# A change to a kernel

A Trainium2 kernel in raw Bass. Each change is traced through the code before it is run; then its result is given, and at the end why.

## The inputs

From the reference program:

~~~python
kernel_name = 'mk_flamingo_gated_d1_seqx_r4_47a221'
~~~

The reference program's inputs, by name, type and shape:

~~~text
x: float32 [8, 512, 256]
ctx_1024: float32 [8, 512, 256]
mask_Bx1x1xS2_ff0: float32 [8, 1, 1, 512]
g_xattn: float32 [1]
g_ffn: float32 [1]
L0_xattn_cq_w: float32 [256, 256]
L0_xattn_cq_b: float32 [256]
L0_xattn_ck_w: float32 [256, 256]
L0_xattn_ck_b: float32 [256]
L0_xattn_cv_w: float32 [256, 256]
L0_xattn_cv_b: float32 [256]
L0_xattn_co_w: float32 [256, 256]
L0_xattn_co_b: float32 [256]
L0_xattn_co_g: float32 [256]
L0_xattn_co_be: float32 [256]
L0_xattn_sq_w: float32 [256, 256]
L0_xattn_sq_b: float32 [256]
L0_xattn_sk_w: float32 [256, 256]
L0_xattn_sk_b: float32 [256]
L0_xattn_sv_w: float32 [256, 256]
L0_xattn_sv_b: float32 [256]
L0_xattn_so_w: float32 [256, 256]
L0_xattn_so_b: float32 [256]
L0_xattn_so_g: float32 [256]
L0_xattn_so_be: float32 [256]
L0_xattn_fi_w: float32 [256, 1024]
L0_xattn_fi_b: float32 [1024]
L0_xattn_fo_w: float32 [1024, 256]
L0_xattn_fo_b: float32 [256]
L0_xattn_fo_g: float32 [256]
L0_xattn_fo_be: float32 [256]
L0_ffn_rms_weight: float32 [256]
L0_ffn_gate_w: float32 [8, 256]
L0_ffn_w1: float32 [8, 896, 256]
L0_ffn_w2: float32 [8, 256, 896]
L0_ffn_w3: float32 [8, 896, 256]
~~~

## The kernel

This version passes the check below. Parts that the changes do not touch are left out, as marked.

~~~python
import concourse.bass as bass
from concourse import mybir
from contextlib import ExitStack
F32 = mybir.dt.float32
F32R = mybir.dt.float32r
BF16 = mybir.dt.bfloat16
U32 = mybir.dt.uint32
I32 = mybir.dt.int32
ALU = mybir.AluOpType
ACT = mybir.ActivationFunctionType
AX = mybir.AxisListType
P = 128
B, S, D = 8, 512, 256
H, DH = 16, 16
F = 1024
I = 896
NE = 8
QT = S // P
KD = D // P
KF = F // P
NP_ = H // 2
G = 4
NG = H // G
# ... lines 24 to 27 left out
KI = I // P
GT = 2
GR = GT * P
T = B * S
STEPS = (2 * T + NE * (GR - 1)) // GR
CAP = T + GR
# ... lines 34 to 45 left out
                22: [">>in0"], 24: ["tb0"], 26: [">>in1"], 28: ["at2"]}
START_ITEMS = ["in0", "in1", "k0", "q0", "k1", "q1", "v0", "v1", ">in0", ">in1"]
START_MAXIMA = {"v1": range(0, 16), ">in1": range(16, LEAD)}
END_ITEMS = ["at3", "tb1", "o0", "o1"]
STAGED = ("in", "k", "q", "tb")
POOL_ITEMS = [">k0", ">q0", ">>norm", "<tb1", ">k1", ">q1", "<finish", ">>ctx0", ">>in0", "tb0",
              ">>ctx1", ">>in1", ">>resid"]
# ... lines 53 to 58 stand in the diff
    name = name.strip("<>")
    return name[:-1] if name[-1].isdigit() else name
def present(name, before, after, after2):
    if name.startswith("<"):
        return bool(before)
    if name.startswith(">>"):
        if not after2:
# ... lines 66 to 90 left out
def positive(count):
    return not isinstance(count, int) or count > 0
def split_products(hi_l, lo_l, hi_r, lo_r):
    return [(hi_l, hi_r), (hi_l, lo_r), (lo_l, hi_r)]
def attention_phase(nc, ctx, A, scratch):
    sb = lambda name, shape, dt=F32: ctx.enter_context(nc.sbuf_tensor(name, shape, dt))
    sem = lambda name: ctx.enter_context(nc.semaphore(name))
    ident = A["ident"]
    w_hi = sb("w_hi", [P, 8, KD, D], F32R)
    w_lo = sb("w_lo", [P, 8, KD, D], F32R)
    rows = {n: sb("row_" + n, [P, D]) for n in ATTN_ROWS}
    cols = sb("cols", [P, 6 * KD])
    col_of = lambda l, what, mt: cols[:, 6 * l + 2 * what + mt:6 * l + 2 * what + mt + 1]
    K, V, O = 1, 2, 3
# ... lines 105 to 110 left out
    with nc.sbuf_tensor("w_raw", [P, 8, KD, D], F32) as w_raw, \
            nc.sbuf_tensor("v_bias", [P, 2 * KD, P], F32) as v_bias, \
# ... lines 113 to 115 left out
            nc.psum_tensor("folded", [P, 2, D], F32) as folded, \
# ... lines 117 to 124 left out
        def _(sp):
# ... lines 126 to 132 left out
            sp.dma_start(scratch["masks"][0], mask_hi[:, :].bitcast(F32)).then_inc(mask_kept, 16)
            sp.wait_ge(mask_lo_made, 1)
            sp.dma_start(scratch["masks"][1], mask_lo[:, :].bitcast(F32)).then_inc(mask_kept, 16)
# ... lines 136 to 138 left out
        def _(dve):
# ... lines 140 to 165 left out
            for l in range(2):
                name = "cs"[l] + "o_b"
                dve.tensor_tensor(rows[name][:, :], folded[:, l], rows[name][:, :], ALU.add)
        @block.tensor
        def _(pe):
            pe.wait_ge(spread, 2 * KD)
            for l in range(2):
                for k in range(KD):
                    ins = pe.matmul(folded[:, l], v_bias[:, KD * l + k], w_raw[:, 4 * l + O, k],
                                    start=k == 0, stop=k == KD - 1)
            ins.then_inc(fold_mm, 1)
# ... lines 177 to 194 left out
    x_tok = sb("x_tok", [P, KEPT, QT, D])
    ctx_t = sb("ctx_t", [P, KD, S])
    at_tok = sb("at_tok", [P, QT, P])
    sum_tok = sb("sum_tok", [P, QT, D])
# ... lines 199 to 206 left out
    ps = ctx.enter_context(nc.psum_tensor("ps", [P, 8, S], F32))
    SCORE, MAXIMA, OUT, MISC = 0, SCORE_BANKS, SCORE_BANKS + MAX_BANKS, SCORE_BANKS + MAX_BANKS + 1
# ... lines 209 to 264 left out
    with nc.Block() as block:
        @block.sync
        def _(sp):
            def load_x(u, cross, b):
# ... lines 269 to 274 left out
                sp.dma_start(x_tok[:, u % KEPT], A["x"][b] if cross else scratch["x1"][b]) \
# ... lines 276 to 280 left out
            def load_mask(u, par, cross, b):
                if positive(u * 64 - 64):
                    sp.wait_ge(score_mm, u * 64 - 64)
                if positive(u):
                    sp.wait_ge(mask_in, u * 32)
                which = b if cross else B
                src = scratch["masks"][:, which:which + 1, :] if isinstance(which, int) \
                    else scratch["masks"][:, bass.ds(which, 1), :]
# ... lines 289 to 292 left out
            def keep_parts(u, kq, mt):
                sp.wait_ge(qk_lo_made, u * 4 + 2 * mt + kq + 1)
                if positive(u):
                    sp.wait_ge((k_in, q_in)[kq], 96 * 2 * u)
                sp.dma_start(scratch["parts"][kq, mt].rearrange("h p n -> p h n"),
                             parts[:, kq].bitcast(F32)).then_inc((k_out, q_out)[kq], 16)
            def load_stack(u, par, kq, mt):
                sp.wait_ge((k_out, q_out)[kq], 16 * (2 * u + mt + 1))
                if positive(2 * u + mt):
                    sp.wait_ge((k_in, q_in)[kq], 96 * (2 * u + mt))
                for slot, part in enumerate(STACKED[kq]):
                    src = scratch["parts"][kq, mt, part].rearrange("(a h d) n -> h d a n", a=4, h=2)
                    for half in range(2):
                        row = BLOCK * half + DH * slot
# ... lines 307 to 309 left out
            def keep_maxima(u, g):
                sp.wait_ge(nz_turned, u * NG + g + 1)
                if positive(u * NG + g - 1):
                    sp.wait_ge(nm_in, 64 * (u * NG + g - 1))
                sp.dma_start(scratch["maxima"][g % 2], nzt[:, g % 2, :]).then_inc(nm_out, 16)
            def load_maxima(u, par, g):
                sp.wait_ge(nm_out, 16 * (u * NG + g + 1))
                if positive(u * NG + g):
                    sp.wait_ge(nm_in, 64 * (u * NG + g))
                src = scratch["maxima"][g % 2].rearrange("(b z h i t) n -> z h i t b n", b=4, z=4,
# ... lines 320 to 326 left out
            def store(u, cross, b):
                sp.wait_ge(shift_made, u + 1)
                sp.dma_start(scratch["x1" if cross else "x2"][b], sum_tok[:, :, :]) \
# ... lines 330 to 387 left out
        def _(pool):
            def spread_row(name):
                return rows[name][:, :].unsqueeze(1).to_broadcast([P, QT, D])
# ... lines 391 to 401 left out
            def item(name, stage, u, cross, b):
                kind = kind_of(name)
                n = int(name[-1]) if name[-1].isdigit() else 0
                if kind == "ctx":
                    if positive(2 * u):
# ... lines 407 to 409 left out
                elif kind == "in":
                    if positive(2 * u):
# ... lines 412 to 414 left out
                elif kind in ("k", "q"):
                    what = "kq".index(kind)
                    if positive(2 * u + n):
# ... lines 418 to 421 left out
                elif kind == "tb":
                    if positive(2 * u):
# ... lines 424 to 426 left out
                elif kind == "norm":
# ... lines 428 to 432 left out
                elif kind == "resid":
                    pool.wait_ge(tr_in, u * KD + KD)
                    x = x_tok[:, u % KEPT]
                    pool.tensor_tensor(x, x, spread_row("co_b" if cross else "so_b"), ALU.add) \
                        .then_inc(res_made, 1)
                elif kind == "finish":
# ... lines 439 to 448 left out
                    pool.tensor_tensor(sum_tok[:, :, :], sum_tok[:, :, :],
                                       spread_row("co_be" if cross else "so_be"), ALU.add) \
# ... lines 451 to 459 left out
            def period(u, par, now, before, after, after2):
                places = {name: stage for slot in period_banks(before, after, after2)
                          for name, _, stage in slot}
# ... lines 463 to 480 left out
        def _(act):
            held = {}
            def up(ready, done, count, bank, stage, name, u, b, bias=None):
# ... lines 484 to 487 left out
                if bias is None:
                    act.activation(staged[:, stage], ps[:, bank], ACT.Copy).then_inc(done, 1)
                else:
                    act.activation(staged[:, stage], ps[:, bank], ACT.Identity, bias=bias) \
                        .then_inc(done, 1)
            def item(name, bank, stage, u, cross, b, par):
# ... lines 494 to 497 left out
                elif kind == "tb":
                    up(tb_mm, tb_up, u * KD + n + 1, bank, stage, name, u, b)
                elif kind in ("k", "q"):
# ... lines 501 to 503 left out
                elif kind == "v":
                    act.wait_ge(v_mm, u * 2 + n + 1)
                    act.activation(vaug[:, par, 2 * n:2 * n + 2, :, 0:DH],
                                   ps[:, bank].rearrange("p (t h d) -> p t h d", t=2, d=DH),
                                   ACT.Copy).then_inc(v_made, 1)
# ... lines 509 to 515 left out
            def outputs(u, g):
                act.wait_ge(pv_mm, u * (NG * QT) + QT * g + QT)
                act.activation(ev[:, :], ps[:, OUT], ACT.Copy).then_inc(ev_made, 1)
# ... lines 519 to 523 left out
            def period(u, par, now, before, after, after2):
                banks = period_banks(before, after, after2)
                last = [(in_lo_made, (u + 2) * KD)] if after else []
                held.update({n: list(last) for n in range(STAGES)})
                late = []
                for s in range(SLOTS):
                    for half in range(2):
                        e = 2 * s + half
                        act.wait_ge(score_mm, u * 64 + e + 1)
                        if positive(u * (NG * QT) + (e - 8) // 4 + 1):
                            act.wait_ge(pv_mm, u * (NG * QT) + (e - 8) // 4 + 1)
                        act.activation(probs[:, e % 8], ps[:, score_bank(e, par)], ACT.Exp,
# ... lines 536 to 551 left out
        def _(dve):
            def item(name, bank, u, cross, b, par):
                kind, n = kind_of(name), int(name[-1])
                bank += MISC
                if kind == "at":
                    dve.wait_ge(at_tr, u * NG + n + 1)
                    src = ps[:, bank].rearrange("p (q j d) -> p q j d", q=QT, j=G)
                    if positive(u * NG + n):
# ... lines 560 to 567 left out
                elif kind == "o":
                    dve.wait_ge(o_mm, u * 2 + n + 1)
                    if n == 0:
                        dve.wait_ge(res_made, u + 1)
                        if positive(u):
                            dve.wait_ge(stored, u * 16)
                    dve.tensor_tensor(sum_tok[:, 2 * n:2 * n + 2],
                                      ps[:, bank].rearrange("p (t d) -> p t d", t=2),
                                      x_tok[:, u % KEPT, 2 * n:2 * n + 2], ALU.add) \
# ... lines 577 to 579 left out
            def gather(n, s_stats, s_aggr, s_var, count):
# ... lines 581 to 585 left out
                dve.tensor_scalar(var_eps[:, n], mv[:, n, :, 1], LN_EPS, None, ALU.add) \
                    .then_inc(s_var, 1)
            def x_moments(step, u, b):
                if step == 0:
                    dve.wait_ge(x_in, u * 16 + 16)
                    if positive(b):
# ... lines 592 to 594 left out
                else:
                    if positive(b):
# ... lines 597 to 609 left out
            def reduce_max(u, m, par):
                g, i, qt, half = max_place(m)
                if m % 16 == 0 and positive(u * NG + g - 1):
                    dve.wait_ge(nz_made, u * NG + g - 1)
                dve.wait_ge(max_mm, u * 64 + m + 1)
                dve.tensor_reduce(nraw[:, g % 2, qt, half, i:i + 1], ps[:, max_bank(m, par)], AX.X,
# ... lines 616 to 647 left out
            def period(u, par, now, before, after, after2):
                banks = period_banks(before, after, after2)
                late = []
                for s in range(SLOTS):
# ... lines 652 to 655 left out
                    for m in (2 * s + LEAD, 2 * s + LEAD + 1):
                        if m < 64:
                            reduce_max(u, m, par)
                        elif after:
# ... lines 660 to 666 left out
        def _(pe):
# ... lines 668 to 677 left out
            def turn(bank, src, mt):
                for qt in range(QT):
                    ins = pe.transpose(ps[:, bank, qt * P:(qt + 1) * P],
                                       src[:, qt, mt * P:(mt + 1) * P], ident[:, :])
                return ins
            def product(out, left, right):
                terms = [t for ls, rs in zip(left, right) for t in split_products(*ls, *rs)]
                for n, (l_, r_) in enumerate(terms):
                    ins = pe.matmul(out, l_, r_, start=n == 0, stop=n == len(terms) - 1)
                return ins
            def item(name, place, u, cross, b):
# ... lines 689 to 711 left out
                elif kind == "v":
                    for t in range(2):
                        c = slice((2 * n + t) * P, (2 * n + t + 1) * P)
                        ins = product(ps[:, bank, t * D:(t + 1) * D],
                                      [(key_side[0][:, k, c], key_side[1][:, k, c]) for k in range(KD)],
                                      [w(V, k, slice(0, D)) for k in range(KD)])
                    ins.then_inc(v_mm, 1)
                elif kind == "at":
                    pe.wait_ge(ev_made, u * NG + n + 1)
                    for qt in range(QT):
                        ins = pe.transpose(ps[:, bank, qt * P:(qt + 1) * P],
                                           ev[:, qt * P:(qt + 1) * P], ident[:, :])
                    ins.then_inc(at_tr, 1)
# ... lines 725 to 727 left out
                elif kind == "o":
                    if n == 0:
                        pe.wait_ge(c_lo_made, u * KD + KD)
                    for t in range(2):
                        c = slice((2 * n + t) * P, (2 * n + t + 1) * P)
                        ins = product(ps[:, bank, t * D:(t + 1) * D],
                                      [(c_hi[:, k, c], c_lo[:, k, c]) for k in range(KD)],
                                      [w(O, k, slice(0, D)) for k in range(KD)])
                    ins.then_inc(o_mm, 1)
# ... lines 737 to 760 left out
            def values(u, g, kt, par):
                pe.wait_ge(exp_made, u * 64 + 16 * g + 4 * kt + 4)
                if kt == 0:
                    if positive(u * NG + g):
# ... lines 765 to 767 left out
                for j in range(G):
                    ins = pe.matmul(ps[32 * j:32 * j + 32, OUT], vaug[:, par, kt, G * g + j],
                                    probs[:, (4 * kt + j) % 8], start=kt == 0, stop=kt == QT - 1,
                                    tile_position=(0, 32 * j))
                ins.then_inc(pv_mm, 1)
# ... lines 773 to 784 left out
            def period(u, par, now, before, after, after2):
                last = [(at_norm, u * NG - 1)] if before else []
                if u == 0:
                    last.append((in_up, 2 * KD))
                taken.update({n: list(last) for n in range(MISC_BANKS)})
                banks = period_banks(before, after, after2)
                for s in range(SLOTS):
# ... lines 792 to 796 left out
                    for m in (2 * s + LEAD, 2 * s + LEAD + 1):
                        if m < 64:
                            maximum(u, m, par)
                        elif after:
# ... lines 801 to 803 left out
                    if s % 2:
                        if s >= 3:
                            values(u, (s - 3) // 8, (s - 3) // 2 % 4, par)
                        elif before:
                            values(u - 1, NG - 1, QT - 1, 1 - par)
            run(pe, start, period, end)
def gelu_phase(nc, ctx, A, scratch):
    sb = lambda name, shape, dt=F32: ctx.enter_context(nc.sbuf_tensor(name, shape, dt))
    sem = lambda name: ctx.enter_context(nc.semaphore(name))
# ... lines 813 to 816 left out
    fo_hi = sb("fo_hi", [P, KF, D], F32R)
    fo_lo = sb("fo_lo", [P, KF, D], F32R)
    gate_hi = sb("gate_hi", [P, KD, NE], F32R)
    gate_lo = sb("gate_lo", [P, KD, NE], F32R)
    rows = {n: sb("row_" + n, [P, D]) for n in GELU_ROWS}
    fi_b = sb("fi_b", [P, KF])
    neg_half = sb("neg_half2", [P, QT])
    before = sb("before", [P, P], BF16)
# ... lines 825 to 827 left out
    with nc.sbuf_tensor("gate_raw", [P, KD, NE], F32) as gate_raw, \
# ... lines 829 to 849 left out
        def _(act):
# ... lines 851 to 853 left out
            act.activation(half_g[:, :], tanh_g[:, 1:2], ACT.Copy, scale=0.5)
# ... lines 855 to 866 left out
        def _(pool):
# ... lines 868 to 875 left out
            pool.tensor_scalar(first_row[:, :], experts[:, :], float(CAP), 0.0, ALU.mult, ALU.add)
    x2_tok = sb("x2_tok", [P, 2, QT, D])
    resid = sb("g_resid", [P, 2, QT, D])
    x_tok = sb("gx_tok", [P, 2, QT, D])
    s_tok = sb("s_tok", [P, QT, D])
    h_tok = sb("gh_tok", [P, QT, D])
# ... lines 882 to 906 left out
    ps = ctx.enter_context(nc.psum_tensor("ps_g", [P, 8, S], F32))
    FI, FO, MISC = 0, 2, 6
    BANK = {"hn0": 6, "hn1": 7, "lg": 6, "in0": 7, "rank": 6, "in1": 7}
# ... lines 910 to 941 left out
    with nc.Block() as block:
        @block.sync
        def _(sp):
            def load_x2(b, k):
                if positive(b - 1):
                    sp.wait_ge(res_made, b - 1)
                sp.dma_start(x2_tok[:, k], scratch["x2"][b]).then_inc(x2_in[k], 16)
            load_x2(0, 0)
            sp.dma_start(x_tok[:, 0], A["x"][0]).then_inc(x_in[0], 16)
            def period(i, k, gelu, first, second, following):
                if following:
                    load_x2(i + 1, 1 - k)
                if first:
                    sp.wait_ge(out_made, i * QT)
                    sp.dma_start(scratch["out"][(i - 1) * S:i * S, :].rearrange("(p q) d -> p q d", q=QT),
                                 x_tok[:, 1 - k]).then_inc(stored, 16)
                if following:
                    if positive(i * 16):
# ... lines 960 to 964 left out
        def _(pool):
# ... lines 966 to 969 left out
            def row(name):
                return rows[name][:, :].unsqueeze(1).to_broadcast([P, QT, D])
            def residual(b, k):
                pool.wait_ge(tr_in, b * KD + KD)
                if positive(b * QT - QT):
                    pool.wait_ge(sum_made, b * QT - QT)
                pool.tensor_tensor(resid[:, k], x2_tok[:, k], row("fo_b"), ALU.add) \
# ... lines 977 to 982 left out
            def scatter(b, k, s):
                pool.wait_ge(row_made, b + 1)
                for n in range(QT * s, QT * s + QT):
                    pool.indirect_dma_start(
                        out=scratch["xs"], in_=hn_tok[:, k, n % QT], in_offset=None,
# ... lines 988 to 1014 left out
        def _(act):
            def high(dst, bank, done, ready, count):
                act.wait_ge(ready, count)
                act.activation(dst, ps[:, bank], ACT.Copy).then_inc(done, 1)
# ... lines 1019 to 1024 left out
            def period(i, k, gelu, first, second, following):
                for s in range(KF):
                    if gelu:
                        act.wait_ge(fi_mm, i * KF + s + 1)
                        earlier, done = (s - 4) % KF, i * 4 - (4 if s < 4 else 0)
                        if earlier in POOL_LO and (s >= 4 or positive(i)):
                            act.wait_ge(lo_pool, done + POOL_LO.index(earlier) + 1)
                        if earlier in DVE_LO and (s >= 4 or positive(i)):
                            act.wait_ge(lo_dve, done + DVE_LO.index(earlier) + 1)
                        act.activation(gelu_out[:, s % 4], ps[:, FI + s % 2], ACT.Gelu, bias=fi_col(s)) \
                            .then_inc(gelu_made, 1)
                        act.wait_ge(gelu_made, i * KF + s + 1)
                        if positive(i * KF + s - 3):
                            act.wait_ge(fo_mm, i * KF + s - 3)
                        act.activation(in_hi[:, s % 4], gelu_out[:, s % 4], ACT.Copy) \
# ... lines 1040 to 1047 left out
        def _(dve):
            def low(dst, high, bank, done, ready, count):
                dve.wait_ge(ready, count)
                dve.tensor_tensor(dst, ps[:, bank], high.bitcast(F32), ALU.subtract).then_inc(done, 1)
# ... lines 1052 to 1065 left out
            def variance(n, done):
                dve.tensor_scalar(var_eps[:, n], mv[:, n, :, 1], LN_EPS, None, ALU.add) \
# ... lines 1068 to 1074 left out
            def route_to_picks(b, k):
                n = [0]
                def link(ins):
                    n[0] += 1
                    ins.then_inc(route, 1)
# ... lines 1080 to 1082 left out
                link(dve.tensor_copy(logits[:, :, :], ps[:, BANK["lg"], 0:QT * NE]
# ... lines 1084 to 1104 left out
                dve.tensor_tensor(picks[:, :, :], onehot[:, 0], onehot[:, 1], ALU.add) \
                    .then_inc(picks_made, 1)
                return n[0]
            def route_to_slots(b, begun):
                n = [begun]
                def link(ins):
                    n[0] += 1
                    ins.then_inc(route, 1)
                    dve.wait_ge(route, b * ROUTE_STEPS + n[0])
                dve.wait_ge(rank_mm, b + 1)
                ranks = ps[:, BANK["rank"]]
                for qt in range(QT):
                    link(dve.tensor_tensor(running[:, qt + 1], ranks[:, (QT + qt) * NE:(QT + qt + 1) * NE],
                                           running[:, qt], ALU.add))
                link(dve.tensor_tensor(place[:, :, :],
                                       ranks[:, 0:QT * NE].rearrange("p (q e) -> p q e", q=QT),
                                       running[:, 0:QT], ALU.add))
                link(dve.tensor_tensor(place[:, :, :], place[:, :, :],
                                       first_row[:, :].unsqueeze(1).to_broadcast([P, QT, NE]),
                                       ALU.add))
                for s in range(2):
                    link(dve.tensor_tensor(weighed[:, s], onehot[:, s], place[:, :, :], ALU.mult))
                link(dve.tensor_reduce(slot_f[:, :], weighed[:, :, :, :].rearrange("p s q e -> p (s q) e"),
                                       AX.X, ALU.add))
                if positive(b):
# ... lines 1130 to 1135 left out
            def layer_sum(i, k):
                dve.wait_ge(fo_mm, i * KF)
                dve.wait_ge(res_made, i)
                if positive(i * QT - QT):
                    dve.wait_ge(y_made, i * QT - QT)
                for qt in range(QT):
                    dve.tensor_tensor(s_tok[:, qt], ps[:, FO + qt, 0:D], resid[:, k, qt],
                                      ALU.add).then_inc(sum_made, 1)
# ... lines 1144 to 1152 left out
            def gated_sum(i, k):
                dve.wait_ge(gained, i * QT)
                for qt in range(QT):
                    dve.tensor_tensor(s_tok[:, qt], s_tok[:, qt], rows["fo_be"][:, :],
                                      ALU.add).then_inc(shifted, 1)
                dve.wait_ge(shifted, i * QT)
                dve.wait_ge(x_in[k], loads(i - 1, k))
                for qt in range(QT):
                    dve.scalar_tensor_tensor(x_tok[:, k, qt], s_tok[:, qt], tanh_g[:, 0:1],
                                             x_tok[:, k, qt], ALU.mult, ALU.add) \
# ... lines 1163 to 1166 left out
            def hidden(i, k):
# ... lines 1168 to 1173 left out
                dve.scalar_tensor_tensor(var_eps[:, 2], mean_sq[:, :], RMS_EPS, mv[:, 2, :, 1],
                                         ALU.add, ALU.add).then_inc(h_var, 1)
            def outputs(i, k):
                dve.wait_ge(h_root, i)
                if positive(i - 2):
                    dve.wait_ge(scattered, (i - 2) * (16 * 2 * QT))
                for qt in range(QT):
                    dve.scalar_tensor_tensor(hn_tok[:, k, qt, 0:D], h_tok[:, qt],
                                             rstd[:, 2, qt:qt + 1], rows["rms"][:, :],
                                             ALU.mult, ALU.mult).then_inc(hn_made, 1)
                for qt in range(QT):
                    dve.scalar_tensor_tensor(x_tok[:, k, qt], h_tok[:, qt], tanh_g[:, 1:2],
                                             x_tok[:, k, qt], ALU.mult, ALU.add) \
# ... lines 1187 to 1217 left out
        def _(pe):
            def turn(bank, src, mt):
                for qt in range(QT):
                    ins = pe.transpose(ps[:, bank, qt * P:(qt + 1) * P],
                                       src[:, qt, mt * P:(mt + 1) * P], ident[:, :])
                return ins
            def product(out, left, right):
                terms = [t for ls, rs in zip(left, right) for t in split_products(*ls, *rs)]
                for n, (l_, r_) in enumerate(terms):
                    ins = pe.matmul(out, l_, r_, start=n == 0, stop=n == len(terms) - 1)
                return ins
            def turn_in(b, k, mt):
                if mt == 0:
                    pe.wait_ge(x2_in[k], loads(b, k))
                if positive(b * KD + mt):
                    pe.wait_ge(a_lo_made, b * KD + mt)
                turn(BANK[f"in{mt}"], x2_tok[:, k], mt).then_inc(tr_in, 1)
            def turn_hn(b, k, mt):
                if mt == 0:
                    pe.wait_ge(hn_made, b * QT + QT)
                    if positive(b):
                        pe.wait_ge(slots_made, b)
                turn(BANK[f"hn{mt}"], hn_tok[:, k], mt).then_inc(tr_hn, 1)
            def second_product(b, mt):
# ... lines 1242 to 1245 left out
                if mt == 0:
                    if positive(b * QT):
                        pe.wait_ge(sum_made, b * QT)
                for qt in range(QT):
# ... lines 1250 to 1252 left out
                    for n, (left, right) in enumerate(terms):
                        ins = pe.matmul(ps[:, FO + qt, 0:D], left, right, start=mt == 0 and n == 0,
                                        stop=mt == KF - 1 and n == len(terms) - 1)
                ins.then_inc(fo_mm, 1)
            for mt in range(KD):
                turn_in(0, 0, mt)
            def period(i, k, gelu, first, second, following):
                for s in range(KF):
                    if gelu:
                        if s == 0:
                            pe.wait_ge(a_lo_made, i * KD + KD)
                        if positive(i * KF + s - 1):
                            pe.wait_ge(gelu_made, i * KF + s - 1)
                        c = slice(s * P, (s + 1) * P)
                        product(ps[:, FI + s % 2], [(fi_hi[:, m, c], fi_lo[:, m, c]) for m in range(KD)],
# ... lines 1268 to 1276 left out
                    if s == 3 and second:
                        pe.wait_ge(hn_lo_made, (i - 2) * KD + KD)
                        for qt in range(QT):
                            c = slice(qt * P, (qt + 1) * P)
                            ins = product(ps[:, BANK["lg"], qt * NE:(qt + 1) * NE],
                                          [(hn_hi[:, m, c], hn_lo[:, m, c]) for m in range(KD)],
                                          [(gate_hi[:, m], gate_lo[:, m]) for m in range(KD)])
                        ins.then_inc(lg_mm, 1)
                    if s == 3 and following:
                        turn_in(i + 1, 1 - k, 0)
                    if s == 4 and second:
                        pe.wait_ge(picks_made, i - 1)
                        flat = picks[:, :, :].rearrange("p q e -> p (q e)")
                        pe.matmul(ps[:, BANK["rank"], 0:QT * NE], before[:, :], flat, start=True,
                                  stop=True)
                        pe.matmul(ps[:, BANK["rank"], QT * NE:2 * QT * NE], ones_sq[:, :], flat,
# ... lines 1293 to 1296 left out
def expert_phase(nc, ctx, A, scratch):
    sb = lambda name, shape, dt=F32: ctx.enter_context(nc.sbuf_tensor(name, shape, dt))
    sem = lambda name: ctx.enter_context(nc.semaphore(name))
    ident, experts, running = A["ident"], A["experts"], A["running"]
    table = sb("table", [P, 2, STEPS], I32)
    half_g = A["half_g"]
    expert_of = sb("expert_of", [P, STEPS])
# ... lines 1304 to 1306 left out
    zeros = sb("zeros", [P, GT, DX])
    ps = ctx.enter_context(nc.psum_tensor("ps_e", [P, 8, 512], F32))
    with nc.sbuf_tensor("steps_f", [P, STEPS], F32) as steps_f, \
# ... lines 1310 to 1312 left out
            nc.sbuf_tensor("past", [P, NE, STEPS], F32) as past, \
            nc.sbuf_tensor("trash", [P, GT], F32) as trash, \
            nc.sbuf_tensor("found", [P, 6, STEPS], F32) as found, \
# ... lines 1316 to 1320 left out
        def _(pool):
            pool.iota(steps_f[:, :], pattern=[[1, STEPS]], base=0, channel_multiplier=0,
                      allow_small_or_imprecise_dtypes=True).then_inc(iota_s, 1)
            pool.iota(trash[:, :], pattern=[[P, GT]], base=T, channel_multiplier=1,
                      allow_small_or_imprecise_dtypes=True).then_inc(iota_s, 1)
        @block.vector
        def _(dve):
            n = [0]
            def step(ins):
                n[0] += 1
                ins.then_inc(chain_sem, 1)
# ... lines 1332 to 1337 left out
            over = past[:, :, 0:T // GR + 1]
            j = steps_f[:, 0:T // GR + 1]
            step(dve.tensor_scalar(found[:, 0, 0:T // GR + 1], j, float(GR), None, ALU.mult))
            step(dve.tensor_tensor(over, count.unsqueeze(2).to_broadcast([P, NE, T // GR + 1]),
                                   found[:, 0, 0:T // GR + 1].unsqueeze(1)
                                   .to_broadcast([P, NE, T // GR + 1]), ALU.is_gt))
            step(dve.tensor_reduce(need[:, :], over, AX.X, ALU.add))
            step(dve.tensor_copy(upto[:, 0], need[:, :]))
            for r, reach in enumerate((1, 2, 4)):
                step(dve.tensor_copy(upto[:, r + 1, 0:reach], upto[:, r, 0:reach]))
                step(dve.tensor_tensor(upto[:, r + 1, reach:], upto[:, r, reach:],
                                       upto[:, r, 0:NE - reach], ALU.add))
            step(dve.tensor_tensor(past[:, :, :],
                                   steps_f[:, :].unsqueeze(1).to_broadcast([P, NE, STEPS]),
                                   upto[:, 3].unsqueeze(2).to_broadcast([P, NE, STEPS]), ALU.is_ge))
            by_step = past[:, :, :].rearrange("p e n -> p n e")
            expert, begun, spare, inside, row = (found[:, m] for m in range(5))
            step(dve.tensor_reduce(expert, by_step, AX.X, ALU.add))
            step(dve.tensor_scalar(spare, expert, float(NE), None, ALU.is_ge))
            step(dve.tensor_scalar(expert_of[:, :], expert, float(NE - 1), None, ALU.min))
            step(dve.tensor_tensor(past[:, :, :], past[:, :, :],
                                   need[:, :].unsqueeze(2).to_broadcast([P, NE, STEPS]), ALU.mult))
            step(dve.tensor_reduce(begun, by_step, AX.X, ALU.add))
            step(dve.tensor_tensor(inside, steps_f[:, :], begun, ALU.subtract))
            step(dve.tensor_scalar(found[:, 5], spare, -1.0, 1.0, ALU.mult, ALU.add))
            step(dve.tensor_tensor(inside, inside, found[:, 5], ALU.mult))
            step(dve.tensor_scalar(inside, inside, float(GR), None, ALU.mult))
            step(dve.scalar_tensor_tensor(row, expert, float(CAP), inside, ALU.mult, ALU.add))
# ... lines 1366 to 1368 left out
        def _(sp):
            sp.wait_ge(counts_made, 1)
            for e in range(NE):
                at = sp.value_load(counts_i[0:1, e:e + 1], min_val=0, max_val=T)
                sp.dma_start(scratch["xs"][bass.ds(at + e * CAP, GR), :]
                             .rearrange("(t p) d -> p t d", p=P), zeros[:, :, :]).then_inc(padded, 16)
            sp.dma_start(scratch["xs"][NE * CAP:NE * CAP + GR, :]
                         .rearrange("(t p) d -> p t d", p=P), zeros[:, :, :]).then_inc(padded, 16)
            sp.dma_start(scratch["out"][T:T + GR, :].rearrange("(t p) d -> p t d", p=P),
                         zeros[:, :, 0:D]).then_inc(padded, 16)
# ... lines 1379 to 1383 left out
            sp.wait_ge(padded, 16 * (NE + 2))
    w_hi = sb("we_hi", [P, 2, 3, KD * I], F32R)
    w_lo = sb("we_lo", [P, 2, 3, KD * I], F32R)
    x_raw = sb("x_raw", [P, 2, GT, DX])
    sided = sb("sided", [P, 2, GT])
    half_tanh = sb("half_tanh", [P, GT])
    shares = sb("shares", [P, 2, GT])
# ... lines 1391 to 1401 stand in the diff
    xt_mm = sem("xt_mm")
    xhi_made = sem("xhi_made")
    xlo_made = sem("xlo_made")
    up_mm = sem("up_mm")
    silu_made = sem("silu_made")
    u_made = sem("u_made")
    uhi_made = sem("uhi_made")
    ulo_made = sem("ulo_made")
    down_kt = sem("down_kt")
    eo_made = sem("eo_made")
# ... lines 1412 to 1417 stand in the diff
    with nc.Block() as block:
        @block.sync
        def _(sp):
            def body(i, k, last):
                n = i * 2 + k
                e = sp.value_load(table[0:1, 0, n:n + 1], min_val=0, max_val=NE - 1)
                r = sp.value_load(table[0:1, 1, n:n + 1], min_val=0, max_val=NE * CAP)
                if n >= 2:
                    sp.wait_ge(xt_mm, n * 2 - 2)
                    sp.wait_ge(share_side, 2 * (n - 1))
                    sp.wait_ge(target_kept, n - 1)
                sp.dma_start(x_raw[:, k], scratch["xs"][bass.ds(r, GR), :]
                             .rearrange("(t p) d -> p t d", p=P)).then_inc(x_in[k], 16)
                for c in range(3):
                    if isinstance(n, int) and n == 0:
                        continue
                    if positive(n * 3 - 2 + c):
                        sp.wait_ge(wlo_made, n * 3 - 2 + c)
                    sp.dma_start(w_raw[:, c], A["experts_w"][bass.ds(e, 1), c]
                                 .rearrange("o p n -> (o p) n")).then_inc(raw_in[c], 16)
            over_steps(sp, body)
        @block.vector
        def _(dve):
            def lo_of_w(n, k, c):
                dve.wait_ge(whi_made, n * 3 + c + 1)
                dve.tensor_tensor(w_lo[:, k, c], w_raw[:, c], w_hi[:, k, c].bitcast(F32),
# ... lines 1444 to 1450 stand in the diff
                if n:
                    dve.wait_ge(share_tanh, n)
                dve.scalar_tensor_tensor(sided[:, 0], x_raw[:, k, :, FIRST], expert_of[:, n:n + 1],
                                         x_raw[:, k, :, GAP], ALU.is_equal, ALU.mult) \
                    .then_inc(share_side, 1)
                dve.wait_ge(share_side, 2 * n + 1)
                dve.scalar_tensor_tensor(sided[:, 1], sided[:, 0], 2.0, x_raw[:, k, :, GAP],
                                         ALU.mult, ALU.subtract).then_inc(share_side, 1)
            def share_of(n, k):
                dve.wait_ge(share_tanh, n + 1)
                if n >= 2:
                    dve.wait_ge(eo_made, GT * (n - 1))
                dve.tensor_scalar(shares[:, k], half_tanh[:, :], half_g[:, 0:1], half_g[:, 0:1],
                                  ALU.mult, ALU.add).then_inc(share_made, 1)
            lo_of_x(0, 0, 0)
            lo_of_x(0, 0, 1)
            for c in range(3):
                lo_of_w(0, 0, c)
# ... lines 1469 to 1480 stand in the diff
                    if it == 5:
                        share_of(n, k)
                    if last:
# ... lines 1484 to 1491 stand in the diff
            def keep_rows(i, n, k):
                pool.wait_ge(x_in[k], i * 16 + 16)
                if n >= 3:
                    pool.wait_ge(added, 16 * GT * (n - 2))
                pool.tensor_copy(targets[:, n % 3], x_raw[:, k, :, ROW]).then_inc(target_kept, 1)
            def add(n, t):
                pool.wait_ge(eo_made, GT * n + t + 1)
                if t == 0:
                    pool.wait_ge(target_kept, n + 1)
# ... lines 1501 to 1521 stand in the diff
        @block.scalar
        def _(act):
            def hi_of_w(n, k, c):
                act.wait_ge(raw_in[c], n * 16 + 16)
                if n >= 2:
                    act.wait_ge(up_mm, (n - 1) * 2 * KI)
                if c == 2 and n >= 2:
                    act.wait_ge(down_kt, n * KI - KI)
# ... lines 1530 to 1541 stand in the diff
                    act.wait_ge(share_made, n)
                act.activation(half_tanh[:, :], sided[:, 1], ACT.Tanh, scale=0.5) \
                    .then_inc(share_tanh, 1)
# ... lines 1545 to 1554 stand in the diff
            for c in range(3):
                hi_of_w(0, 0, c)
# ... lines 1557 to 1578 stand in the diff
        @block.tensor
        def _(pe):
# ... lines 1581 to 1596 stand in the diff
                    cut = lambda part, kt: part[:, k, c, kt * I + it * P:kt * I + (it + 1) * P]
                    terms = [t for kt in range(KD)
# ... lines 1599 to 1612 stand in the diff
                    rows = slice(t * P, (t + 1) * P)
# ... lines 1614 to 1620 stand in the diff
            turn_rows(0, 0, 0, 1)
            def body(i, k, last):
                n = i * 2 + k
# ... lines 1624 to 1638 stand in the diff
        sb = lambda name, shape, dt=F32: ctx.enter_context(nc.sbuf_tensor(name, shape, dt))
        A["ident"] = sb("ident", [P, P])
        A["spare"] = sb("spare", [P, 8, S])
        A["fi_raw"] = A["spare"][:, 0:4].rearrange("p (k a) n -> p k (a n)", k=KD)
        A["fo_raw"] = A["spare"][:, 4:8].rearrange("p k (a n) -> p (k a) n", n=D)
        A["gelu_weights_in"] = ctx.enter_context(nc.semaphore("gelu_weights_in"))
        A["tanh_g"] = sb("tanh_g", [P, 2])
# ... lines 1646 to 1649 left out
        xs = nc.dram_tensor("xs", [NE * CAP + GR, DX], F32).ap()
        x2 = nc.dram_tensor("x2", [B, P, QT, D], F32).ap()
        x1 = nc.dram_tensor("x1", [B, P, QT, D], F32).ap()
        parts = nc.dram_tensor("parts_kept", [2, KD, 2, P, S], F32).ap()
        maxima = nc.dram_tensor("maxima", [2, P, QT * 32], F32).ap()
        masks = nc.dram_tensor("masks", [2, B + 1, S], F32).ap()
        scratch = {"x1": x1, "x2": x2, "xs": xs, "out": out, "parts": parts,
# ... lines 1657 to 1665 left out
        with ExitStack() as phase:
            attention_phase(nc, phase, A, scratch)
        with ExitStack() as phase:
            gelu_phase(nc, phase, A, scratch)
        with ExitStack() as phase:
            expert_phase(nc, phase, A, scratch)
def kernel(**inputs):
# ... lines 1673 to 1685 left out
    tokens = lambda a: np.asarray(a).reshape(B, QT, P, D).transpose(0, 2, 1, 3)
# ... lines 1687 to 1706 left out
    out = nc.dram_tensor("out", [T + GR, D], F32, kind="ExternalOutput").ap()
    build(nc, A, out)
    r = run_bass_kernel_spmd(nc, [arrays], core_ids=[0])
    return r.results[0]["out"][:T].reshape(B, P, QT, D).transpose(0, 2, 1, 3).reshape(B, S, D)
~~~

## The check

Each version is built for the chip and then run in the instruction-level simulator with its race detector on. The run must end, and the outputs must be finite and agree with the reference within bounds. A version can fail by a data race, a semaphore race, a deadlock, NaN or inf, wrong values, a read of memory that it has not written, or a refusal by the build. The simulator fills memory that was never written with NaN and refuses most reads of bytes that still belong to an earlier tile. The race detector takes semaphore waits and drains, with what follows from them, as order. Queue order serves between TensorE's matmuls and transposes, except in the row-tile case below; on another engine it does not order a compute instruction's write after an earlier compute instruction's read, whatever the distance. It also counts as data races, when nothing orders them, two engines on one PSUM bank and 32-partition quadrant, reads included; two matmuls from different row tiles of one tiling mode into one bank and quadrant; and two Pool instructions in which different Q7 cores both read or both write the same 16 partitions, the cores being counted from each operand's start partition. A wait on an engine's compute instruction covers its earlier compute instructions. Most reads of SBUF or PSUM bytes last written under another tensor's name are refused, padding included.

## Change 1, to the kernel above

~~~diff
--- before.py
+++ after.py
@@ -53,6 +53,7 @@
 STAGES, KEPT = 3, 4
 POOL_LO, DVE_LO = (2, 3, 4, 5), (0, 1, 6, 7)
 ROUTE_STEPS = 24
+UPS, LAG = 3, 4
 DX = D + 3
 GAP, FIRST, ROW = D, D + 1, D + 2
 def kind_of(name):
@@ -1391,11 +1392,11 @@
     targets = sb("targets", [P, 3, GT], U32)
     x_hi = sb("x_hi", [P, 2, KD, GR], F32R)
     x_lo = sb("x_lo", [P, 2, KD, GR], F32R)
-    silu = sb("silu", [P, 2, GR])
-    u_f = sb("u_f", [P, 2, GR])
+    silu = sb("silu", [P, UPS, GR])
+    u_f = sb("u_f", [P, UPS, GR])
     u_hi = sb("u_hi", [P, KI, GR], F32R)
     u_lo = sb("u_lo", [P, KI, GR], F32R)
-    eo = sb("eo_sb", [P, GT, D])
+    eo = sb("eo_sb", [P, 2, GT, D])
     x_in = [sem("x_in0"), sem("x_in1")]
     whi_made = sem("whi_made")
     wlo_made = sem("wlo_made")
@@ -1412,6 +1413,7 @@
     target_kept, share_side, share_tanh, share_made = (
         sem(n) for n in ("target_kept", "share_side", "share_tanh", "share_made"))
     added = sem("added")
+    OUT_BANK, X_BANK = UPS, 7
     def over_steps(eng, body, prologue=None):
         for n in range(STEPS):
             body(n // 2, n % 2, n == STEPS - 1)
@@ -1444,7 +1446,7 @@
                                   ALU.subtract).then_inc(wlo_made, 1)
             def lo_of_x(n, k, mt):
                 dve.wait_ge(xhi_made, n * 2 + mt + 1)
-                dve.tensor_tensor(x_lo[:, k, mt], ps[:, 7, 0:GR], x_hi[:, k, mt].bitcast(F32),
+                dve.tensor_tensor(x_lo[:, k, mt], ps[:, X_BANK, mt * GR:(mt + 1) * GR], x_hi[:, k, mt].bitcast(F32),
                                   ALU.subtract).then_inc(xlo_made, 1)
             def side(i, n, k):
                 dve.wait_ge(x_in[k], i * 16 + 16)
@@ -1469,12 +1471,12 @@
             def body(i, k, last):
                 n = i * 2 + k
                 for it in range(KI):
-                    slot = (k + it) % 2
-                    dve.wait_ge(silu_made, n * KI + it + 1)
-                    dve.wait_ge(up_mm, n * (2 * KI) + 2 * it + 2)
-                    if positive(n * KI + it - 1):
-                        dve.wait_ge(ulo_made, n * KI + it - 1)
-                    dve.tensor_tensor(u_f[:, slot], ps[:, 2 * slot + 1, 0:GR], silu[:, slot],
+                    q = n * KI + it
+                    dve.wait_ge(silu_made, q + 1)
+                    dve.wait_ge(up_mm, 2 * q + 2)
+                    if q >= UPS:
+                        dve.wait_ge(ulo_made, q - UPS + 1)
+                    dve.tensor_tensor(u_f[:, q % UPS], ps[:, q % UPS, GR:2 * GR], silu[:, q % UPS],
                                       ALU.mult).then_inc(u_made, 1)
                     if it == 2:
                         side(i, n, k)
@@ -1484,8 +1486,8 @@
                         continue
                     if it in (1, 3, 5):
                         lo_of_w(n + 1, 1 - k, it // 2)
-                    if it in (4, 6):
-                        lo_of_x(n + 1, 1 - k, (it - 4) // 2)
+                    if it in (2, 4):
+                        lo_of_x(n + 1, 1 - k, (it - 2) // 2)
             over_steps(dve, body)
         @block.gpsimd
         def _(pool):
@@ -1501,21 +1503,24 @@
                 if n or t:
                     pool.wait_ge(added, 16 * (GT * n + t))
                 pool.indirect_dma_start(
-                    out=scratch["out"], in_=eo[:, t], in_offset=None,
+                    out=scratch["out"], in_=eo[:, n % 2, t], in_offset=None,
                     out_offset=bass.IndirectOffsetOnAxis(ap=targets[:, n % 3, t:t + 1], axis=0),
                     compute_op=ALU.add).then_inc(added, 16)
             def body(i, k, last):
                 n = i * 2 + k
                 for it in range(KI):
-                    slot = (k + it) % 2
-                    pool.wait_ge(uhi_made, n * KI + it + 1)
-                    pool.tensor_tensor(u_lo[:, it], u_f[:, slot], u_hi[:, it].bitcast(F32),
+                    q = n * KI + it
+                    pool.wait_ge(uhi_made, q + 1)
+                    pool.tensor_tensor(u_lo[:, it], u_f[:, q % UPS], u_hi[:, it].bitcast(F32),
                                        ALU.subtract).then_inc(ulo_made, 1)
                     if it == 0:
                         keep_rows(i, n, k)
-                    if n and it in (3, 6):
-                        add(n - 1, it // 6)
+                    if n >= 2 and it == 1:
+                        add(n - 2, 1)
+                    if n and it == 5:
+                        add(n - 1, 0)
             over_steps(pool, body)
+            add(STEPS - 2, 1)
             for t in range(GT):
                 add(STEPS - 1, t)
             pool.wait_ge(added, 16 * GT * STEPS)
@@ -1530,12 +1535,13 @@
                 act.activation(w_hi[:, k, c], w_raw[:, c], ACT.Copy).then_inc(whi_made, 1)
             def hi_of_x(n, k, mt):
                 act.wait_ge(xt_mm, n * 2 + mt + 1)
-                act.activation(x_hi[:, k, mt], ps[:, 7, 0:GR], ACT.Copy).then_inc(xhi_made, 1)
+                act.activation(x_hi[:, k, mt], ps[:, X_BANK, mt * GR:(mt + 1) * GR], ACT.Copy).then_inc(xhi_made, 1)
             def hi_of_u(n, k, it):
                 act.wait_ge(u_made, n * KI + it + 1)
                 if positive(n * KI + it + 1 - KI):
                     act.wait_ge(down_kt, n * KI + it + 1 - KI)
-                act.activation(u_hi[:, it], u_f[:, (k + it) % 2], ACT.Copy).then_inc(uhi_made, 1)
+                act.activation(u_hi[:, it], u_f[:, (n * KI + it) % UPS], ACT.Copy) \
+                    .then_inc(uhi_made, 1)
             def tanh_of(n):
                 act.wait_ge(share_side, 2 * n + 2)
                 if n:
@@ -1545,10 +1551,10 @@
             def put_out(n, k):
                 act.wait_ge(down_kt, n * KI + KI)
                 act.wait_ge(share_made, n + 1)
-                if n:
-                    act.wait_ge(added, 16 * GT * n)
+                if n >= 2:
+                    act.wait_ge(added, 16 * GT * (n - 1))
                 for t in range(GT):
-                    act.activation(eo[:, t], ps[:, 4 + t, 0:D], ACT.Copy,
+                    act.activation(eo[:, k, t], ps[:, OUT_BANK + GT * k + t, 0:D], ACT.Copy,
                                    scale=shares[:, k, t:t + 1]).then_inc(eo_made, 1)
             hi_of_x(0, 0, 0)
             hi_of_x(0, 0, 1)
@@ -1557,22 +1563,22 @@
             def body(i, k, last):
                 n = i * 2 + k
                 for it in range(KI):
-                    slot = (k + it) % 2
-                    act.wait_ge(up_mm, n * (2 * KI) + 2 * it + 1)
-                    if positive(n * KI + it - 1):
-                        act.wait_ge(u_made, n * KI + it - 1)
-                    act.activation(silu[:, slot], ps[:, 2 * slot, 0:GR], ACT.Silu) \
+                    q = n * KI + it
+                    act.wait_ge(up_mm, 2 * q + 1)
+                    if q >= UPS:
+                        act.wait_ge(u_made, q - UPS + 1)
+                    act.activation(silu[:, q % UPS], ps[:, q % UPS, 0:GR], ACT.Silu) \
                         .then_inc(silu_made, 1)
                     if it:
                         hi_of_u(n, k, it - 1)
-                    if it == 2 and n:
+                    if it == 5 and n:
                         put_out(n - 1, 1 - k)
                     if it == 3:
                         tanh_of(n)
                     if it in (0, 2, 4) and not last:
                         hi_of_w(n + 1, 1 - k, it // 2)
-                    if it in (3, 6) and not last:
-                        hi_of_x(n + 1, 1 - k, it // 6)
+                    if it in (1, 3) and not last:
+                        hi_of_x(n + 1, 1 - k, it // 2)
                 hi_of_u(n, k, KI - 1)
             over_steps(act, body)
             put_out(STEPS - 1, (STEPS - 1) % 2)
@@ -1581,16 +1587,16 @@
             def turn_rows(i, n, k, mt):
                 if mt == 0:
                     pe.wait_ge(x_in[k], i * 16 + 16)
-                if positive(n * 2 + mt):
-                    pe.wait_ge(xlo_made, n * 2 + mt)
+                if n:
+                    pe.wait_ge(xlo_made, n * 2 - 1 + mt)
                 for t in range(GT):
-                    ins = pe.transpose(ps[:, 7, t * P:(t + 1) * P],
+                    ins = pe.transpose(ps[:, X_BANK, mt * GR + t * P:mt * GR + (t + 1) * P],
                                        x_raw[:, k, t, mt * P:(mt + 1) * P], ident[:, :])
                 ins.then_inc(xt_mm, 1)
             def up(n, k, it):
-                slot = (k + it) % 2
-                if positive(n * KI + it - 1):
-                    pe.wait_ge(u_made, n * KI + it - 1)
+                q = n * KI + it
+                if q >= UPS:
+                    pe.wait_ge(u_made, q - UPS + 1)
                 for c in range(2):
                     if it == 0:
                         pe.wait_ge(wlo_made, n * 3 + c + 1)
@@ -1599,14 +1605,14 @@
                              for t in split_products(cut(w_hi, kt), cut(w_lo, kt),
                                                      x_hi[:, k, kt], x_lo[:, k, kt])]
                     for m, (left, right) in enumerate(terms):
-                        ins = pe.matmul(ps[:, 2 * slot + c, 0:GR], left, right, start=m == 0,
+                        ins = pe.matmul(ps[:, q % UPS, c * GR:(c + 1) * GR], left, right, start=m == 0,
                                         stop=m == len(terms) - 1)
                     ins.then_inc(up_mm, 1)
             def down(n, k, it):
                 if it == 0:
                     pe.wait_ge(wlo_made, n * 3 + 3)
-                    if positive(n):
-                        pe.wait_ge(eo_made, GT * n)
+                    if n >= 2:
+                        pe.wait_ge(eo_made, GT * (n - 1))
                 pe.wait_ge(ulo_made, n * KI + it + 1)
                 w2 = slice(it * D, (it + 1) * D)
                 for t in range(GT):
@@ -1614,7 +1620,7 @@
                     terms = split_products(u_hi[:, it, rows], u_lo[:, it, rows],
                                            w_hi[:, k, 2, w2], w_lo[:, k, 2, w2])
                     for m, (left, right) in enumerate(terms):
-                        ins = pe.matmul(ps[:, 4 + t, 0:D], left, right, start=it == 0 and m == 0,
+                        ins = pe.matmul(ps[:, OUT_BANK + GT * k + t, 0:D], left, right, start=it == 0 and m == 0,
                                         stop=it == KI - 1 and m == len(terms) - 1)
                 ins.then_inc(down_kt, 1)
             turn_rows(0, 0, 0, 0)
@@ -1624,15 +1630,13 @@
                 pe.wait_ge(xlo_made, n * 2 + 2)
                 for it in range(KI):
                     up(n, k, it)
-                    if it >= 3:
-                        down(n, k, it - 3)
-                    elif it < 2 and not (isinstance(n, int) and n == 0):
-                        down(n - 1, 1 - k, KI - 2 + it)
-                    if it in (2, 5) and not last:
-                        turn_rows(i + k, n + 1, 1 - k, it // 5)
-                down(n, k, KI - 3)
+                    q = n * KI + it - LAG
+                    if q >= 0:
+                        down(q // KI, q // KI % 2, q % KI)
+                    if it < KD and not last:
+                        turn_rows(i + k, n + 1, 1 - k, it)
             over_steps(pe, body)
-            for it in (KI - 2, KI - 1):
+            for it in range(KI - LAG, KI):
                 down(STEPS - 1, (STEPS - 1) % 2, it)
 def build(nc, A, out):
     with ExitStack() as ctx:
~~~

### Trace

1. Hunks in order.
- Constants: `UPS, LAG = 3, 4`.
- `silu` and `u_f` go from 2 to 3 slots; `eo` gains a leading dimension of 2.
- `OUT_BANK, X_BANK = UPS, 7`, so up banks are 0 to 2, out banks 3 to 6, and transposes stay in bank 7.
- `lo_of_x` reads bank 7 at columns `mt*GR`, with GR = 256.
- DVE body: u product from bank `q % 3`, columns 256:512; wait `ulo_made >= q-2`; `lo_of_x` moves to it 2 and 4.
- Pool: `eo[:, n % 2, t]`; `u_f[:, q % UPS]`; adds move to it 1 (n-2, t=1) and it 5 (n-1, t=0), plus a tail add.
- ACT: `hi_of_x` reads by half of bank 7; `hi_of_u` slot; `put_out` wait and banks; silu slot and wait; `put_out` moves to it 5, `hi_of_x` to it 1 and 3.
- PE: `turn_rows` wait and columns; `up` bank and columns; `down` bank, wait and lag; tail of 4 downs.

2. Shapes. `ps_e` is `[P, 8, 512]` F32, one 2 KiB bank per second index. Columns 0:256 and 256:512 are halves of one bank, so no matmul crosses a bank. Out banks are 3 + 2k + t, giving 3, 4 for k=0 and 5, 6 for k=1. There is no overlap with 0 to 2 or 7. SBUF growth is 1 KiB each for `silu` and `u_f`, and 2 KiB for `eo`, per partition; the total cannot be formed, since other tensors are left out.

3. Does `start` of one half destroy the other half? In `up`, c=0 finishes all its terms before c=1 begins. The Trainium skill's PSUM page says `first_mm` clears bits over the bank and not data, so the finished c=0 sums survive. Values in the halves are sound.

4. Up bank between engines. PE for q=0, bank 0: c=0 terms write columns 0:256, and `ins.then_inc(up_mm, 1)` makes up_mm 1. Then c=1 terms write columns 256:512 of the same bank and up_mm becomes 2. ACT: `act.wait_ge(up_mm, 2*q+1)`, that is 1, then `act.activation(silu[:, q % UPS], ps[:, q % UPS, 0:GR], ACT.Silu)`. Can the ACT read run during the c=1 matmuls? PE waits before c=1 only on `wlo_made` when it == 0, and nothing at all for it > 0. For q=3 (n=0, it=3) the wait `u_made >= 1` comes before c=0, and c=1 follows without a wait. ACT needs `up_mm >= 7` and `u_made >= 1`; neither covers the c=1 writes of q=3, which end at up_mm 8. All 128 partitions are in both accesses, hence all four quadrants. The PSUM page states that a TensorE write and a ScalarE read in one bank and quadrant collide even on disjoint columns. In the previous layout c=0 sat in bank `2 * slot` and c=1 in `2 * slot + 1`, so a wait of 2q+1 was enough there. This is an unordered pair at every q.

5. Bank 7 at the start, reached earlier. PE: `turn_rows(0, 0, 0, 0)` waits for `x_in`, transposes into columns 0:256, xt_mm = 1. `turn_rows(0, 0, 0, 1)` with n = 0 skips `if n:` and transposes into columns 256:512 at once. ACT: `hi_of_x(0, 0, 0)` waits `xt_mm >= 1` and reads bank 7, columns 0:256. Nothing orders that read against the second pair of transposes. The old wait, `positive(n * 2 + mt)` with `xlo_made >= 1`, held the second turn until the first half had been consumed by both ACT and DVE. That wait is gone.

6. Same bank, ACT with DVE. `hi_of_x(0,0,1)` waits only `xt_mm >= 2`. `lo_of_x(0,0,0)` on DVE waits `xhi_made >= 1` and reads bank 7. ACT may read columns 256:512 while DVE reads columns 0:256. The check counts reads too, so this is a second unordered pair in bank 7.

7. Middle trip, n=2. PE at it 0 turns n+1=3 with `xlo_made >= 5`, at it 1 with `xlo_made >= 6`. Value 6 is both halves of n=2, which says nothing about the first half of n=3. ACT at it 1 runs `hi_of_x(3, 1, 0)` on `xt_mm >= 7`, while the it-1 turn raises xt_mm to 8. The pattern repeats. Across steps there is also mt=0 of n+1 at `2n+1`: `xlo_made` 2n+1 covers only half 0 of step n, but PE body n began with `pe.wait_ge(xlo_made, n * 2 + 2)`, so this one closes.

8. Reuse of `u_f` and `silu`. DVE at q=3 writes `u_f[0]` after `ulo_made >= 1`; Pool's subtract of q=0 follows `uhi_made >= 1`, so both readers are done. ACT at q=3 writes `silu[0]` after `u_made >= 1`, which covers the DVE read of q=0. PE at q=3 rewrites bank 0 after `u_made >= 1`, which covers the DVE read and, through `silu_made`, the ACT read. Closed.

9. `u_hi` and `u_lo` with LAG 4. `down` of q-4 follows `up` of q. ACT `hi_of_u` at q waits `down_kt >= q-6`, issued by PE at up index q-3. Pool's write of `u_lo[it]` waits `uhi_made`, which follows that `down_kt` wait. No cycle. At the end the loop has done downs through 7*STEPS-5, and the tail covers it 3 to 6.

10. Out banks and `eo`. `down` at n=2, it 0 waits `eo_made >= 2`, freeing banks 3 and 4 after `put_out(0)`. `put_out(n-1)` at it 5 of body n waits `down_kt >= 7n`; PE issues the last such down at it 3 of body n. `put_out(2)` waits `added >= 32`, both adds of step 0: add(0,0) at body 1 it 5 and add(0,1) at body 2 it 1, both before. Pool at body n it 5 waits for `eo_made` from ACT at its it 5, and ACT there needs nothing from Pool's later work. No deadlock. `added` values stay in step, as add(n-2,1) precedes add(n-1,0), and the tail begins with add(STEPS-2,1).

11. Moved `x_hi`, `x_lo` writes. ACT at body n it 1 writes `x_hi[:, 1-k]`, last read by ups of n-1; ACT's earlier `up_mm >= 14n+1` covers them. DVE's `x_lo` at it 2 is behind `up_mm` too. Closed.

12. Ranking. The bank 7 collision at the start (step 5) and the up-bank collision at each q (step 4) are missing orders that hold on every schedule. No deadlock or value fault precedes them. The forecast is a PSUM bank conflict reported as a data race, first between PE's second pair of transposes and ACT's first read of bank 7.

Verdict before the run: it fails with a data race (chance of passing: 4 in 100).

### Result

The version failed with a data race.

~~~text
PsumBankConflict: PSUM bank conflict (core 0): Activation READ(ps_e) and the earlier PE WRITE(ps_e) both use PSUM bank 7, partitions 0-31, and nothing orders them: the earlier instruction is PE instruction #6232 and engine Activation is only synchronized with PE instructions through #6230.
Prior Instruction I-28394 :  PE Matmult out=[dt.float32@ps_e_set+3968:[[4096, 128], [1, 128]]] in=[dt.float32@ident_set:[[128, 128], [1, 128]], dt.float32@x_raw_set+387:[[1036, 128], [1, 128]]] start_tensor_calc=True stop_tensor_calc=True is_transpose=True tile_size=(128, 128) tile_position=(0, 0)  update:S[xt_mm]++1
Current Instruction I-25914 : ACT Activation wait:S[xt_mm]>=1 out=[dt.float32r@x_hi_set:[[1024, 128], [1, 256]]] in=[dt.float32@ps_e_set+3584:[[4096, 128], [1, 256]], 0, 1, 0] func=ActivationFunctionType.Copy  update:S[xhi_made]++1
~~~

## Trying a fix

Step 5 found this fault. The message's ACT Copy waits only for `xt_mm>=1`, so it is synchronized through PE #6230, while transpose #6232 still writes bank 7. Steps 6 and 4 name the sibling gaps, `lo_of_x` against `hi_of_x` and the silu wait `2 * q + 1`; both need mending too.

~~~diff
--- before.py
+++ after.py
@@ -1446,5 +1446,5 @@
                                   ALU.subtract).then_inc(wlo_made, 1)
             def lo_of_x(n, k, mt):
-                dve.wait_ge(xhi_made, n * 2 + mt + 1)
+                dve.wait_ge(xhi_made, n * 2 + 2)
                 dve.tensor_tensor(x_lo[:, k, mt], ps[:, X_BANK, mt * GR:(mt + 1) * GR], x_hi[:, k, mt].bitcast(F32),
                                   ALU.subtract).then_inc(xlo_made, 1)
@@ -1535,5 +1535,5 @@
                 act.activation(w_hi[:, k, c], w_raw[:, c], ACT.Copy).then_inc(whi_made, 1)
             def hi_of_x(n, k, mt):
-                act.wait_ge(xt_mm, n * 2 + mt + 1)
+                act.wait_ge(xt_mm, n * 2 + 2)
                 act.activation(x_hi[:, k, mt], ps[:, X_BANK, mt * GR:(mt + 1) * GR], ACT.Copy).then_inc(xhi_made, 1)
             def hi_of_u(n, k, it):
@@ -1565,5 +1565,5 @@
                 for it in range(KI):
                     q = n * KI + it
-                    act.wait_ge(up_mm, 2 * q + 1)
+                    act.wait_ge(up_mm, 2 * q + 2)
                     if q >= UPS:
                         act.wait_ge(u_made, q - UPS + 1)
~~~

Bank 7 now passes whole from PE to ACT to DVE, and `xlo_made` at the body start returns it before the next turns. Each up bank likewise passes whole. The new risk is a deadlock: DVE at `it` 2 waits for ACT's copy at `it` 3, but that copy needs only the product and `side` issued before the wait. A fault hidden in left-out lines remains possible. Chance of passing: 88 in 100.

The patched version passed the check.

The run confirms that with the three stronger waits the reported race is gone, no other is reported, and there is no deadlock; the patched version was not run on a chip. The patch cures the fault but gives up two overlaps: silu with the c=1 matmuls, and the half-by-half handover in bank 7. No hunk was tested alone. The forecast's copy "needs only the product and `side`" is too narrow: it also waits on `xt_mm` and, through the silu before it, on `up_mm`.

## Why change 1 failed

The deciding rule is in the message and on the Trainium skill's PSUM page: two engines must be ordered per bank and 32-partition quadrant, even when their columns are disjoint. Before the change the `xlo_made` wait protected bank 7, and separate banks `2 * slot + c` protected the up products. A chip would be harmed if the accesses overlap in time: the page gives `PSUM_COLLISION` and mostly wrong data for colliding readers.

The trace in hindsight. The forecast was right. Step 5 decided it: it named the skipped `if n:` wait and the pair in the message. The first result settles step 5 only. The up-bank pair of step 4 and the ACT with DVE pair of step 6 follow from the printed waits but were not reported. The patched version has neither: its silu waits `2 * q + 2`, and its `lo_of_x` waits `n * 2 + 2`. The recurrence in step 7 is removed by the same `hi_of_x` wait. The space total was left open in step 2 because tensors are left out; the failing version reached the simulator, so the build did not refuse it.

To carry over. When two results that had separate PSUM banks, or took turns in one bank, are packed as column halves of a bank, check that any two accesses by different engines to one quadrant of that bank are ordered, reads against reads included. Between a write and a read, either the reader waits for the last write, or the next write waits until the reader is done, as the old `xlo_made` wait had it; two engines that both read the bank must be ordered with each other too.
